# A change to a kernel

A Trainium2 kernel in raw Bass. Each change is traced through the code before it is run; then its result is given, and at the end why.

## The inputs

From the reference program:

~~~python
kernel_name = 'mk_decoder_postln_d1_seqx_r8_6158b8'
~~~

The reference program's inputs, by name, type and shape:

~~~text
x: float32 [32, 64, 128]
ctx_1024: float32 [32, 64, 128]
L0_attn_in_proj_w: float32 [384, 128]
L0_attn_in_proj_b: float32 [384]
L0_attn_out_proj_w: float32 [128, 128]
L0_attn_out_proj_b: float32 [128]
L0_xattn_Wq: float32 [128, 128]
L0_xattn_bq: float32 [128]
L0_xattn_Wk: float32 [128, 128]
L0_xattn_bk: float32 [128]
L0_xattn_Wv: float32 [128, 128]
L0_xattn_bv: float32 [128]
L0_xattn_Wo: float32 [128, 128]
L0_xattn_bo: float32 [128]
L0_ffn_sW1: float32 [1, 128, 512]
L0_ffn_sb1: float32 [1, 512]
L0_ffn_sW2: float32 [1, 512, 128]
L0_ffn_sb2: float32 [1, 128]
L0_ffn_rW1: float32 [15, 128, 256]
L0_ffn_rb1: float32 [15, 256]
L0_ffn_rW2: float32 [15, 256, 128]
L0_ffn_rb2: float32 [15, 128]
L0_ffn_gW: float32 [128, 15]
L0_ffn_gb: float32 [15]
~~~

## The kernel

This version passes the check below. Parts that the changes do not touch are left out, as marked.

~~~python
from contextlib import ExitStack
import concourse.bass as bass
from concourse import mybir
F32 = mybir.dt.float32
I32 = mybir.dt.int32
BF16 = mybir.dt.bfloat16
ALU = mybir.AluOpType
ACT = mybir.ActivationFunctionType
AX_X = mybir.AxisListType.X
P = 128
E = 128
S, B = 32, 64
T = S * B
NG = T // P
# ... lines 15 to 21 stand in the diff
TURN = (8, 12)
EPS = 1e-5
W_Q, W_K, W_V, W_O, X_Q, X_K, X_V, X_O = (i * E for i in range(8))
C_ID = 0
# ... lines 26 to 36 left out
TOPK = 3
EW = FE + 2 * E + 2
# ... lines 39 to 41 left out
NB = 8
NS = 5
XW = E + 2
# ... lines 45 to 48 left out
def build(nc, x_t, x_n, ctx_k, ctx_v, w_pack, c_pack, b_col, b_row, e_w, e_b2, g_w, g_b, k_row, dst_rows, out):
    v_scr = nc.dram_tensor("v_scr", [T, E], F32).ap()
    x1_scr = nc.dram_tensor("x1_scr", [T, E], F32).ap()
    x_srt = nc.dram_tensor("x_srt", [ROWS, XW], F32).ap()
    y_tok = nc.dram_tensor("y_tok", [NT * P + TOPK * T, E], F32).ap()
    with ExitStack() as ctx:
        def sb(name, shape, dt=F32):
            return ctx.enter_context(nc.sbuf_tensor(name, shape, dt))
        def sem(name):
            return ctx.enter_context(nc.semaphore(name))
        psum = ctx.enter_context(nc.psum_tensor("psum", [P, 8 * 512], F32))
        bank = [psum[:, 512 * i:512 * i + 512] for i in range(8)]
        weights = sb("weights", [P, 8 * E])
        consts = sb("consts", [P, C_END])
        bias_cols = sb("bias_cols", [P, 3])
        bias_rows = sb("bias_rows", [P, R_END])
# ... lines 65 to 71 stand in the diff
        ctxT_k = sb("ctxT_k", [P, OCT, 4, P])
        ctxT_v = sb("ctxT_v", [P, OCT, 4, P])
        v_rows = sb("v_rows", [P, NG, E])
        v_blocks = sb("v_blocks", [P, B, E])
# ... lines 76 to 81 left out
        turned_room = sb("turned_room", [P, 2048])
        x1_pre = sb("x1_pre", [P, 2, 4, E])
# ... lines 84 to 117 left out
        logit_max = sb("logit_max", [P, NG])
        logit_sum = sb("logit_sum", [P, NG])
        top_gates = sb("top_gates", [P, 4, 8])
        top_experts = sb("top_experts", [P, 4, 8], mybir.dt.uint32)
        mean_var3 = sb("mean_var3", [P, NG, 2])
        rstd3 = sb("rstd3", [P, NG])
# ... lines 124 to 130 stand in the diff
        x2_pre = x1_pre
        bn3 = probs[:, 2, 0:NG * 6].rearrange("p (g a) -> p g a", g=NG)
        selected = probs[:, 0, 0:4 * TOPK * NE].rearrange("p (a b) -> p a b", b=NE)
        one_hot = probs[:, 0, 256:256 + 4 * TOPK * NE].rearrange("p (g k e) -> p g k e", g=4, k=TOPK)
        gates = probs[:, 1, 0:NG * (NE + 1)].rearrange("p (g e) -> p g e", g=NG)
# ... lines 136 to 138 left out
        x1T_out = x1T_room.rearrange("p (o l c t n) -> p c n l t o", o=OCT, l=4, c=NC, t=16, n=2)
        q_heads2 = q_heads_room.rearrange("p (a b h) -> p a b h", a=2, h=4)
        probs2 = k_heads_room[:, 0:3072].rearrange("p (a b) -> p a b", a=3)
# ... lines 142 to 149 stand in the diff
        ctx_kv_room = k_heads2[:, :, :, :].rearrange("p a o m -> p (a o m)")
        v_pairs_room = v_pairs[:, :, :, :, :].rearrange("p g a b c -> p (g a b c)")
# ... lines 152 to 159 left out
        x_tile = k_heads_room[:, 0:NB * XW].rearrange("p (a b) -> p a b", a=NB)
        o = NB * XW
# ... lines 162 to 166 left out
        ident = consts[:, C_ID:C_ID + P]
# ... lines 168 to 170 left out
        m_h4 = consts[:, C_H4:C_H4 + 4]
# ... lines 172 to 174 left out
        s_prep = sem("s_prep")
# ... lines 176 to 185 left out
        s_k_heads = sem("s_k_heads")
# ... lines 187 to 189 left out
        s_exps = sem("s_exps")
# ... lines 191 to 194 left out
        s_head_out = sem("s_head_out")
        s_attn_proj = sem("s_attn_proj")
        s_ln1 = sem("s_ln1")
        s_rstd1 = sem("s_rstd1")
        s_x1 = sem("s_x1")
# ... lines 200 to 245 left out
        s_ctx_row = sem("s_ctx_row")
# ... lines 247 to 250 left out
        s_x1_turned = sem("s_x1_turned")
        s_x1T = sem("s_x1T")
        s_cq_proj = sem("s_cq_proj")
# ... lines 254 to 259 stand in the diff
        s_exps2 = sem("s_exps2")
        s_inv_sums2 = sem("s_inv_sums2")
# ... lines 262 to 271 left out
        s_x2 = sem("s_x2")
        block = ctx.enter_context(nc.Block())
# ... lines 274 to 280 stand in the diff
            for c in range(NC):
                for k in range(TOPK):
                    if (c + k) % 2 == half:
                        queue.dma_start(routed_y[k][:, 4 * c:4 * c + 4, :],
                                        y_tok[NT * P:NT * P + TOPK * T, :].rearrange("(k p g) e -> k p g e", g=NG, p=P)[k][:, 4 * c:4 * c + 4, :]
# ... lines 286 to 291 left out
        def _(sp):
            sp.dma_start(weights[:, 0:4 * E], w_pack[:, 0:4 * E]).then_inc(s_const, 16)
# ... lines 294 to 296 left out
            sp.dma_start(weights[:, 4 * E:8 * E], w_pack[:, 4 * E:8 * E]).then_inc(s_ctx, 16)
            sp.dma_start(ctxT_k[:, :, :, :], ctx_k).then_inc(s_ctx, 16)
            sp.dma_start(ctxT_v[:, :, :, :], ctx_v).then_inc(s_ctx, 16)
# ... lines 300 to 303 left out
            def v_by_batch(c):
                sp.wait_ge(s_v_stored[c], 16)
                for g in range(4):
                    src = v_scr.rearrange("(b t) e -> t b e", t=S)[:, 16 * c:16 * c + 16, 32 * g:32 * g + 32]
                    sp.dma_start(v_blocks[32 * g:32 * g + 32, 16 * c:16 * c + 16, 32 * g:32 * g + 32],
                                 src).then_inc(s_v_blocks[c], 16)
# ... lines 310 to 318 left out
            for c in range(NC):
                sp.wait_ge(s_x1, 4 * c + 4)
                sp.dma_start(x1_scr.rearrange("(g p) e -> p g e", p=P)[:, 4 * c:4 * c + 4, :],
                             x1_pre[:, c % 2, :, :]).then_inc(s_x1_stored[c % 2], 16)
# ... lines 323 to 329 left out
            sp.wait_ge(s_k_heads2, OCT)
# ... lines 331 to 343 left out
            for t in range(NT):
# ... lines 345 to 348 left out
                if t == 0:
                    sp.wait_ge(s_filled, 16 * (NE + 1))
                    sp.wait_ge(s_scattered, 16 * NG * TOPK)
# ... lines 352 to 365 left out
        def _(pe):
            pe.wait_ge(s_const, 48)
            def proj_v(c):
# ... lines 369 to 371 left out
                for j in range(4):
                    g = 4 * c + j
                    mm = pe.matmul(bank[6 + c % 2][:, E * j:E * j + E], xT[:, P * g:P * g + P], weights[:, W_V:W_V + E],
                                   start=True, stop=True)
                mm.then_inc(s_v_proj, 1)
            bank0_reader = [None]
            def bank0_free():
                if bank0_reader[0]:
                    pe.wait_ge(*bank0_reader[0])
# ... lines 381 to 385 left out
            def proj_k(c):
                if c >= 1:
                    pe.wait_ge(s_k_heads, c)
                pe.matmul(bank[1][:, :], weights[:, W_K:W_K + E], xT[:, 512 * c:512 * c + 512],
                          start=True, stop=True).then_inc(s_k_proj, 1)
            def scores(g):
                c, j = g // 4, g % 4
                pe.wait_ge(s_q_heads, c + 1)
                pe.wait_ge(s_k_heads, c + 1)
                if g >= 2:
                    pe.wait_ge(s_exps, g - 1)
                for b in range(4):
                    o = 128 * j + 32 * b
                    mm = pe.matmul(bank[2 + g % 2][:, 128 * b:128 * b + 128], q_heads[:, c % 2, 4 * j + b, :],
                                   k_heads[:, c % 2, :, o:o + 32], start=(b == 0), stop=False, skip_group_check=True)
                mm.then_inc(s_scores, 1)
# ... lines 402 to 405 left out
            def weighted(g):
                pe.wait_ge(s_probs_turned, g + 1)
                pe.wait_ge(s_v_blocks[g // 4], 64)
# ... lines 409 to 416 stand in the diff
                pe.wait_ge(s_head_out, g + 1)
                if g == 0:
# ... lines 419 to 450 stand in the diff
                    scores(i + 1)
                if i == 0:
                    proj_v(2)
                if i < NG:
# ... lines 455 to 457 left out
                if 3 <= i < NG + 3:
# ... lines 459 to 463 left out
                if i == CTX_STEPS[0]:
                    pe.wait_ge(s_ctx, 48)
                if i in CTX_STEPS:
# ... lines 467 to 474 stand in the diff
                for j in range(4):
                    mm = pe.matmul(bank[4][:, E * j:E * j + E], x1T_room[:, 512 * o + P * j:512 * o + P * j + P],
                                   weights[:, X_Q:X_Q + E], start=True, stop=True)
# ... lines 478 to 484 stand in the diff
                for r in range(2):
                    for a in range(2):
                        for n in range(2):
                            cols = slice(64 * (m + n), 64 * (m + n) + 64)
                            mm = pe.matmul(bank[2 * (p % 2) + a][64 * n:64 * n + 64, 256 * r:256 * r + 256],
                                           k_heads2[64 * a:64 * a + 64, r, o, cols], q_heads2[64 * a:64 * a + 64, o % 2, cols, :],
                                           start=(r == 0), stop=False, skip_group_check=True)
                mm.then_inc(s_scores2, 1)
            def subtract_max2(p):
                pe.wait_ge(s_maxes2, p + 1)
                for k in range(2):
                    mm = pe.matmul(bank[2 * (p % 2) + k], neg_id[:, :], maxes2[:, p % 2, :].unsqueeze(1).unsqueeze(3).broadcast_to([P, 2, B, 4]),
                                   start=False, stop=True, skip_group_check=True)
                mm.then_inc(s_shifted2, 1)
            def weighted2(p):
# ... lines 500 to 504 left out
                for b in range(2):
                    for q in range(4):
                        j = 2 * q + b
                        mm = pe.matmul(bank[6 + p % 2][32 * q:32 * q + 32, 128 * b:128 * b + 128],
# ... lines 509 to 515 stand in the diff
                    pe.wait_ge(*chain_reader[b])
                chain_reader[b] = reader
                return bank[b]
            def orow_turned(c):
                pe.wait_ge(s_out_rows, c + 1)
                bk = chain_bank(c, (s_o_rowsT, c + 1))
                for h in range(2):
                    for n in range(2):
                        j = 2 * n + h
                        r = 512 * h + 256 * n + P * h
                        mm = pe.transpose(bk[:, P * j:P * j + P], out_rows[:, c % 2, r:r + P], ident)
                mm.then_inc(s_o_turned, 1)
            def out_proj2(c):
                bk = chain_bank(c, (s_ln2, 3 * c + 1))
                for j in range(4):
                    mm = pe.matmul(bk[:, E * j:E * j + E], o_rowsT[:, c % 2, P * j:P * j + P], weights[:, X_O:X_O + E],
                                   start=True, stop=True)
                mm.then_inc(s_cross_proj, 1)
            def x2_turned(c):
                pe.wait_ge(s_x2, 4 * c + 4)
                bk = chain_bank(c, (s_x2T, c + 1))
                for j in range(4):
                    mm = pe.transpose(bk[:, P * j:P * j + P], x2[:, 4 * c + j, :], ident)
                mm.then_inc(s_x2_turned, 1)
            def logits(c):
                bk = chain_bank(c, (s_logits_shifted, 3 * c + 1))
                for j in range(4):
                    g = 4 * c + j
                    mm = pe.matmul(bk[:, 16 * j:16 * j + NE], x2T[:, P * g:P * g + P], router_w[:, :], start=True, stop=True)
                mm.then_inc(s_logits, 1)
            def ranks(c):
                pe.wait_ge(s_chosen, c + 1)
                bk = chain_bank(c, (s_slots, 3 * c + 1))
                for j in range(4):
# ... lines 550 to 553 left out
                    mm = pe.matmul(o, ones[:, :], carry[:, c, :], start=False, stop=True)
                mm.then_inc(s_ranks, 1)
            def gates_turned(c):
# ... lines 557 to 561 left out
                for j in range(4):
                    mm = pe.transpose(bank[GATE_BANK[c]][0:NE + 1, P * j:P * j + P], gates[:, 4 * c + j, :], ident)
                mm.then_inc(s_gates_turned, 1)
# ... lines 565 to 571 left out
            def shared_out(c, j):
# ... lines 573 to 582 left out
                mm = pe.matmul(o, gatesT[:, c % 2, P * j:P * j + P], expert_b2[:, :], start=False, stop=True)
                if j == 3:
# ... lines 585 to 591 stand in the diff
            proj_cq(0)
            scores2(0)
            for i in range(STEPS2):
                if 3 <= i < NP + 3:
                    weighted2(i - 3)
                if i % PAIRS == 0 and i // PAIRS + 1 < OCT:
# ... lines 598 to 603 stand in the diff
                    if i == turn:
                        orow_turned(c)
# ... lines 606 to 617 left out
            pe.wait_ge(s_q_row, OCT)
# ... lines 619 to 653 left out
            def tile_turned(t):
# ... lines 655 to 657 left out
                pe.transpose(bank[t % 2][:, 0:P], x_tile[:, t % NB, 0:E], ident).then_inc(s_tile_turned, 1)
            def tile_in(t):
# ... lines 660 to 666 left out
                mm.then_inc(s_tile_psum, 1)
            def tile_out(t):
# ... lines 669 to 674 left out
                mm.then_inc(s_tile_out, 1)
# ... lines 676 to 685 left out
            for c in range(0, NC, 2):
                pe.wait_ge(s_y_loaded[c], 16 * TOPK)
                for k in range(2):
                    mm = pe.matmul(bank[c], ident, routed_y[k][:, 4 * c:4 * c + 4, :].rearrange("p g e -> p (g e)"),
                                   start=(k == 0), stop=(k == 1))
                mm.then_inc(s_y12, 1)
        @block.scalar
        def _(act):
            act.dma_start(consts[:, :], c_pack).then_inc(s_const, 16)
            act.dma_start(bias_cols[:, :], b_col).then_inc(s_const, 16)
# ... lines 696 to 701 left out
            def q_masked(c):
# ... lines 703 to 705 left out
                for h in range(4):
                    a = act.activation(q_heads[:, c % 2, :, 32 * h:32 * h + 32],
                                       bank[0][:, :].rearrange("p (b s) -> p b s", s=S), ACT.Identity,
                                       bias=bias_q_masked[:, h:h + 1], scale=m_hg[:, h:h + 1])
                a.then_inc(s_q_heads, 1)
            def k_masked(c):
# ... lines 712 to 714 left out
                for h in range(4):
                    a = act.activation(k_heads[:, c % 2, h, :], bank[1][:, :], ACT.Identity, bias=bias_k_masked[:, h:h + 1],
                                       scale=m_h4[:, h:h + 1])
                a.then_inc(s_k_heads, 1)
            def exps(g):
# ... lines 720 to 722 left out
                act.activation(probs[:, g % 3, :], bank[2 + g % 2][:, :], ACT.Exp, scale=SCALE1).then_inc(s_exps, 1)
            def u_out(g):
# ... lines 725 to 735 stand in the diff
                act.copy(v_rows[:, 4 * c:4 * c + 4, :].rearrange("p g e -> p (g e)"), bank[6 + c % 2][:, :]).then_inc(s_v_rows, 1)
# ... lines 737 to 742 stand in the diff
                                 bank[6 + c % 2].rearrange("p (l t o n) -> p n l t o", l=4, t=16, o=OCT)[:, n, :, :, :])
                a.then_inc(s_x1T, 1)
            def k_masked2(o):
                act.wait_ge(s_ctx_turned, 2 * o + 1)
                for r in range(2):
                    a = act.activation(k_heads2[:, r, o, :].rearrange("p (m i j) -> p m i j", m=8, i=4),
# ... lines 749 to 755 stand in the diff
                    v_out(NC - 1)
                if i - 2 in CTX_STEPS and CTX_STEPS.index(i - 2) % 2 == 0:
                    k_masked2(CTX_STEPS.index(i - 2) // 2)
                if i % 4 == 0 and i // 4 + 1 < NC:
                    q_masked(i // 4 + 1)
                if i % 4 == 1 and i // 4 + 1 < NC:
# ... lines 762 to 769 stand in the diff
                    act.wait_ge(s_scores2, PAIRS * (o - 1))
                for h in heads:
                    a = act.activation(q_heads2[:, o % 2, :, h].rearrange("p (m t) -> p m t", m=8),
# ... lines 773 to 778 stand in the diff
                    act.wait_ge(s_out_psum, p - 2)
                act.activation(probs2[:, p % 3, :].rearrange("p (t g x) -> p g t x", g=4, x=4),
                               psum[:, 1024 * (p % 2):1024 * (p % 2) + 1024].rearrange("p (g t x) -> p g t x", g=4, x=4),
                               ACT.Exp, scale=SCALE2).then_inc(s_exps2, 1)
            def u2_out(p):
# ... lines 784 to 788 left out
                for b in range(2):
                    a = act.copy(dst[:, b, j, :, :, :],
                                 bank[6 + p % 2][:, 128 * b:128 * b + 128].rearrange("p (h j i) -> p h j i", h=2, j=16))
                a.then_inc(s_out_cols, 1)
            def x2T_out(c):
                act.wait_ge(s_x2_turned, c + 1)
                act.copy(x2T[:, 512 * c:512 * c + 512], bank[CHAIN_BANK[c]]).then_inc(s_x2T, 1)
# ... lines 796 to 798 left out
            def payload(c):
                act.wait_ge(s_x2, 4 * c + 4)
                for k in range(1, TOPK):
                    act.copy(payloads[:, 4 * c:4 * c + 4, k, 0:E], x2[:, 4 * c:4 * c + 4, :]).then_inc(s_payloads, 1)
            def orT_out(c):
# ... lines 804 to 806 left out
                act.copy(o_rowsT[:, c % 2, :], bank[CHAIN_BANK[c]]).then_inc(s_o_rowsT, 1)
            def gates_out(c):
# ... lines 809 to 811 left out
                act.copy(gatesT[:, c % 2, :], bank[GATE_BANK[c]][0:NE + 1, :]).then_inc(s_gatesT, 1)
            def shared_gelu(k):
                for a in range(2):
                    act.wait_ge(s_shared_psum, 2 * k + a + 1)
                    if k >= 2 and a == 0:
# ... lines 817 to 826 stand in the diff
                    exps2(i)
                for c, turn in enumerate(TURN):
# ... lines 829 to 858 left out
            for i in range(NT + 1):
                if i < NT:
# ... lines 861 to 864 left out
                    for a in range(2):
                        ins = act.activation(h_tile[:, t % 2, a, :], bank[2 + t % 2][:, P * a:P * a + P], ACT.Gelu,
                                             bias=stage[:, t % NS, EW - 2 + a:EW - 1 + a])
                    ins.then_inc(s_h_tile, 1)
                if i >= 1:
# ... lines 870 to 873 left out
                    act.activation(y_tile[:, t % NB, :], bank[6 + t % 2][:, 0:E], ACT.Copy,
                                   scale=x_tile[:, t % NB, E:E + 1]).then_inc(s_y_tile, 1)
# ... lines 876 to 878 left out
            for c in range(NC):
                act.wait_ge(s_rstd3, 4 * c + 4)
                for g in range(4 * c, 4 * c + (4 if c < NC - 1 else 2)):
                    ins = act.activation(acc[:, g, :], acc[:, g, :], ACT.Identity, bias=nmean3[:, g:g + 1],
                                         scale=rstd3[:, g:g + 1])
                ins.then_inc(s_final, 1)
# ... lines 885 to 888 left out
        def _(dve):
            dve.memset(v_blocks[:, 0:B // 2, :].rearrange("p b e -> p (b e)"), 0.0).then_inc(s_v_zero, 1)
# ... lines 891 to 900 stand in the diff
                                        ALU.mult, ALU.add)
            ins.then_inc(s_k_heads, 1)
            def ctx_out(i):
                o, h = i // 2, i % 2
# ... lines 905 to 918 stand in the diff
                o, h = i // 2, i % 2
                dve.wait_ge(s_ctx_row, i + 1)
                if o >= 2:
                    if h == 0:
                        dve.wait_ge(s_k_heads2, o - 1)
                    else:
                        dve.wait_ge(s_v_pairs, PAIRS * (o - 1))
                dve.transpose((kT, v_turned)[h][:, o % 2, :], ctx_row[:, h, :]).then_inc(s_ctx_turned, 1)
# ... lines 927 to 933 left out
            def row_sum(g):
                dve.wait_ge(s_exps, g + 1)
# ... lines 936 to 941 left out
            def turn(g):
                dve.wait_ge(s_probs, g + 1)
# ... lines 944 to 950 stand in the diff
                    dve.wait_ge(s_x1_stored[c % 2], 16 * (c // 2))
# ... lines 952 to 957 stand in the diff
                ins.then_inc(s_ln1, 1)
                dve.wait_ge(s_ln1, 3 * (c + 1) - 1)
                for j in range(4):
                    ins = dve.bn_aggr(mean_var1[:, c % 2, j, :], bn1[:, c % 2, j, :])
                ins.then_inc(s_ln1, 1)
            def ln1_apply(c):
                dve.wait_ge(s_rstd1, 2 * (c + 1))
# ... lines 965 to 971 stand in the diff
                    row_sum(i - 1)
                if i + 1 < NG:
                    row_max(i + 1)
                if 2 <= i < NG + 2:
                    turn(i - 2)
                if i == CTX_STEPS[0]:
                    dve.wait_ge(s_bias_rows, 16)
                if i in CTX_STEPS:
# ... lines 980 to 991 stand in the diff
                    dve.wait_ge(s_q_turned, o)
                dve.tensor_tensor(q_row.rearrange("p (j h d) -> p j h d", j=16, h=4),
                                  bank[4].rearrange("p (h j d) -> p j h d", h=4, j=16),
                                  bias_rows[:, R_XQ:R_XQ + E].rearrange("p (j d) -> p j d", d=D).unsqueeze(2)
# ... lines 996 to 1004 stand in the diff
                    dve.wait_ge(s_o_turned, o - 1)
                for h in range(2):
                    half = slice(512 * h, 512 * h + 512)
                    ins = dve.transpose(out_rows[:, o % 2, half].rearrange("p (n j d) -> p j n d", n=4, j=16),
                                        out_cols[:, o % 2, half].rearrange("p (j n d) -> p j n d", n=4, j=16))
                ins.then_inc(s_out_rows, 1)
# ... lines 1011 to 1026 left out
            def ln2_stats(c):
# ... lines 1028 to 1034 left out
                for j in range(4):
                    ins = dve.bn_stats(bn2[:, c % 2, j, :], x2_pre[:, c % 2, j, :])
                ins.then_inc(s_ln2, 1)
# ... lines 1038 to 1040 left out
                ins.then_inc(s_ln2, 1)
            def ln2_apply(c):
                dve.wait_ge(s_rstd2, 2 * (c + 1))
                for j in range(4):
                    dve.tensor_scalar(x2[:, 4 * c + j, :], x2_pre[:, c % 2, j, :], mean_var2[:, c % 2, j, 0:1],
                                      rstd2[:, c % 2, j:j + 1], ALU.subtract, ALU.mult).then_inc(s_x2, 1)
            step = [0]
            def routed(ins):
                step[0] += 1
                ins.then_inc(s_routed, 1)
# ... lines 1051 to 1082 left out
            def route_slots(c):
# ... lines 1084 to 1094 left out
                dve.tensor_copy(payloads[:, 4 * c:4 * c + 4, :, E], top_gates[:, 0:4, 0:TOPK]).then_inc(s_slots, 1)
# ... lines 1096 to 1106 left out
            dve.wait_ge(s_head_psum, NG)
            dve.tensor_copy(payloads[:, :, :, E + 1].bitcast(I32),
                            result_rows[:, 0:NG * TOPK].rearrange("p (g k) -> p g k", k=TOPK)).then_inc(s_router_ready, 1)
            dve.wait_ge(s_router_ready, 5)
            def shared_result(c):
                dve.wait_ge(s_shared_out, c + 1)
                dve.scalar_tensor_tensor(out=acc[:, 4 * c:4 * c + 4, :],
                                         in0=x2[:, 4 * c:4 * c + 4, :], scalar=2.0,
                                         in1=bank[4].rearrange("p (g e) -> p g e", e=E),
                                         op0=ALU.mult, op1=ALU.add).then_inc(s_acc, 1)
            for i in range(STEPS2):
# ... lines 1118 to 1123 stand in the diff
                if i + 1 < NP:
                    head_max(i + 1)
# ... lines 1126 to 1131 stand in the diff
                if i == turn + 1:
                    ln2_stats(0)
                if i == turn + 2:
# ... lines 1135 to 1194 left out
            def tile_rows(first):
# ... lines 1196 to 1198 left out
                dve.tensor_tensor(y_rows[:, first:first + n], x_tile[:, first % NB:first % NB + n, E + 1].bitcast(I32),
                                  result_rows[:, NG * TOPK + first:NG * TOPK + first + n], ALU.max).then_inc(s_y_rows, 1)
# ... lines 1201 to 1215 left out
            def third_added(c):
                dve.wait_ge(s_y_loaded[c], 16 * TOPK)
# ... lines 1218 to 1220 left out
            def sum_stats(c):
# ... lines 1222 to 1232 left out
                ins.then_inc(s_ln3, 1)
# ... lines 1234 to 1236 left out
                ins.then_inc(s_ln3, 1)
# ... lines 1238 to 1249 left out
            ins.then_inc(s_y_sum, 1)
        @block.gpsimd
        def _(pool):
            pool.memset(v_blocks[:, B // 2:B, :].rearrange("p b e -> p (b e)"), 0.0).then_inc(s_v_zero, 1)
# ... lines 1254 to 1256 left out
            pool.tensor_tensor(x_rows[:, :, :], x_rows[:, :, :],
                               bias_rows[:, R_BO:R_BO + E].unsqueeze(1).broadcast_to([P, NG, E]), ALU.add).then_inc(s_x_biased, 1)
            def normalise(g):
                pool.wait_ge(s_inv_sums, 2 * (g + 1))
                pool.tensor_tensor(probs[:, g % 3, :].rearrange("p (a t) -> p a t", t=S),
                                   probs[:, g % 3, :].rearrange("p (a t) -> p a t", t=S),
                                   inv_sums[:, g % 2, :].unsqueeze(2).broadcast_to([P, 16, S]), ALU.mult).then_inc(s_probs, 1)
# ... lines 1264 to 1268 left out
            def v_apart(p):
                o, k, m = p // PAIRS, p % PAIRS // 2, p % 2
                pool.wait_ge(s_ctx_turned, 2 * o + 2)
                src = v_turned[:, o % 2, :].rearrange("p (k d h j m) -> p k m j h d", k=2, d=D, h=2, j=8)[:, k, m, :, :, :]
                for n in range(2):
                    ins = pool.tensor_scalar(v_pairs[:, p, :, n, :].rearrange("p j (h d) -> p j h d", d=D), src,
                                             m_n2[:, n:n + 1], None, ALU.mult)
                ins.then_inc(s_v_pairs, 1)
            def normalise2(p):
                pool.wait_ge(s_inv_sums2, 2 * (p + 1))
                pool.tensor_tensor(probs2[:, p % 3, :].rearrange("p (t h) -> p t h", t=B),
                                   probs2[:, p % 3, :].rearrange("p (t h) -> p t h", t=B),
                                   inv_sums2[:, p % 2, :].unsqueeze(2).broadcast_to([P, B, 16]), ALU.mult).then_inc(s_probs2, 1)
# ... lines 1282 to 1285 left out
            def rsqrt2(c):
                pool.wait_ge(s_ln2, 3 * (c + 1))
# ... lines 1288 to 1300 stand in the diff
                    g, k = n // TOPK, n % TOPK
                    if n % 12 == 0 or n == first:
                        pool.wait_ge(s_slots, 3 * (g // 4) + 3)
                        pool.wait_ge(s_payloads, 2 * (g // 4) + 2)
                    pool.indirect_dma_start(out=x_srt, out_offset=bass.IndirectOffsetOnAxis(
                        ap=slot[:, n:n + 1], axis=0), in_=payloads[:, g, k, :], in_offset=None).then_inc(s_scattered, 16)
            for c in range(NC):
                x1_biased(c)
# ... lines 1309 to 1314 stand in the diff
                    rsqrt2(1)
            scatter(0, 12)
# ... lines 1317 to 1320 left out
            for t in range(NT):
                pool.wait_ge(s_y_tile, t + 1)
                pool.wait_ge(s_y_rows, t // 4 + 1)
                pool.indirect_dma_start(out=y_tok, out_offset=bass.IndirectOffsetOnAxis(
                    ap=y_rows[:, t:t + 1].bitcast(mybir.dt.uint32), axis=0),
                    in_=y_tile[:, t % NB, :], in_offset=None).then_inc(s_y_scattered[t % NB], 16)
            def two_added(c):
                pool.wait_ge(s_y_loaded[c], 16 * TOPK)
# ... lines 1329 to 1331 left out
            for c in range(NC):
# ... lines 1333 to 1338 left out
                pool.tensor_scalar(nm, mean_var3[:, 4 * c:4 * c + 4, 0], -1.0, None, ALU.mult).then_inc(s_rstd3, 1)
# ... lines 1340 to 1342 left out
                pool.tensor_tensor(nm, nm, r, ALU.mult).then_inc(s_rstd3, 1)
def layout(inputs):
    import numpy as np
    def f(name):
        return np.asarray(inputs[name])
    x, c = f("x"), f("ctx_1024")
    p = np.arange(P)
    w_in = f("L0_attn_in_proj_w").T
    a = {}
    a["x_t"] = x.transpose(2, 1, 0).reshape(E, T)
    a["x_n"] = x.transpose(1, 0, 2).reshape(NG, P, E).transpose(1, 0, 2)
    tok = c.reshape(PAIRS, OCT, 2, 4, 4, 4, E)
# ... lines 1355 to 1361 stand in the diff
        + [(p // 64 == n)[:, None] for n in range(2)] + [((p // 32) % 2 == r)[:, None] for r in range(2)]
# ... lines 1363 to 1369 stand in the diff
    w2 = np.concatenate([f("L0_ffn_rW2"), f("L0_ffn_sW2").reshape(2, FE, E)])
    w2 = w2.reshape(NX, 2, P, E).transpose(0, 2, 1, 3).reshape(NX, P, 2 * E)
    b1 = np.concatenate([f("L0_ffn_rb1"), f("L0_ffn_sb1").reshape(2, FE)]).reshape(NX, 2, P).transpose(0, 2, 1)
    a["e_w"] = np.concatenate([w1, w2, b1], axis=2)
    a["e_b2"] = np.concatenate([f("L0_ffn_rb2"), f("L0_ffn_sb2")])
    a["g_w"] = f("L0_ffn_gW")
    a["g_b"] = f("L0_ffn_gb")
    e, t = np.arange(NE), np.arange(TABLE)
    a["k_row"] = np.concatenate([e, ROOM * e, t, P * t, P * np.arange(T // P),
                                 (e[None, :] <= e[:, None]).ravel()]).astype(np.float32)
    rows = NT * P + np.arange(TOPK)[None, None, :] * T + np.arange(NG)[None, :, None] + NG * p[:, None, None]
    a["dst_rows"] = np.concatenate([rows.reshape(P, NG * TOPK), P * t[None, :] + p[:, None]], axis=1).astype(np.int32)
# ... lines 1382 to 1394 left out
~~~

## The check

Each version is built for the chip and then run in the instruction-level simulator with its race detector on. The run must end, and the outputs must be finite and agree with the reference within bounds. A version can fail by a data race, a semaphore race, a deadlock, NaN or inf, wrong values, a read of memory that it has not written, or a refusal by the build. The simulator fills memory that was never written with NaN and refuses most reads of bytes that still belong to an earlier tile.

## Change 1, to the kernel above

~~~diff
--- before.py
+++ after.py
@@ -15,7 +15,6 @@
 NC = 4
 D = 8
 NP = NG
-STEPS1 = NG + 8
 STEPS2 = NP + 3
 OCT = 4
 PAIRS = 4
@@ -65,7 +64,6 @@
         neg_id = sb("neg_id", [P, P], BF16)
         bias_k_masked = sb("bias_k_masked", [P, 4])
         bias_q_masked = sb("bias_q_masked", [P, 4])
-        w_out_masked = sb("w_out_masked", [P, 4, E])
         minus_half = sb("minus_half", [P, 4])
         xT = sb("xT", [P, T])
         x_rows = sb("x_rows", [P, NG, E])
@@ -124,7 +122,7 @@
         nmean3 = slot[:, 0:NG].bitcast(F32)
         x1 = x_rows
         probs_turned = turned_room[:, 0:1024].rearrange("p (a b) -> p a b", a=2)
-        head_out = turned_room[:, 1024:2048].rearrange("p (a b) -> p a b", a=2)
+        head_out = turned_room[:, 1024:1024 + 2 * P].rearrange("p (a b) -> p a b", a=2)
         q_heads_room = q_heads[:, :, :, :].rearrange("p a b c -> p (a b c)")
         k_heads_room = k_heads[:, :, :, :].rearrange("p a b c -> p (a b c)")
         v_blocks_room = v_blocks[:, :, :].rearrange("p b e -> p (b e)")
@@ -142,8 +140,9 @@
         o_rowsT = k_heads_room[:, 3072:4096].rearrange("p (a b) -> p a b", a=2)
         out_cols = turned_room[:, :].rearrange("p (a b) -> p a b", a=2)
         out_rows = v_rows[:, :, :].rearrange("p g e -> p (g e)").rearrange("p (a b) -> p a b", a=2)
-        q_row = ctxT_v[:, 0, :, :].rearrange("p a b -> p (a b)")
-        qT = ctxT_v[:, 1:3, :, :].rearrange("p c a b -> p c (a b)")
+        o = NG * TOPK * XW
+        q_row = v_blocks_room[:, o:o + 512]
+        qT = v_blocks_room[:, o + 512:o + 1536].rearrange("p (a b) -> p a b", a=2)
         payloads = v_blocks_room[:, 0:NG * TOPK * XW].rearrange("p (g k e) -> p g k e", g=NG, k=TOPK)
         x2 = payloads[:, :, 0, 0:E]
         acc = x_rows
@@ -254,6 +253,8 @@
         s_q_row = sem("s_q_row")
         s_q_turned = sem("s_q_turned")
         s_q_heads2 = sem("s_q_heads2")
+        s_q_first = sem("s_q_first")
+        s_q_first_v = sem("s_q_first_v")
         s_scores2 = sem("s_scores2")
         s_maxes2 = sem("s_maxes2")
         s_shifted2 = sem("s_shifted2")
@@ -274,7 +275,12 @@
         SP = mybir.EngineType.SP
         SCALE1 = float(D) ** -0.5
         SCALE2 = float(E) ** -0.5
-        CTX_STEPS = (1, 2, 3, 5, 6, 7, 9, 10)
+        CTX_STEPS = (1, 2, 5, 6)
+        V_STEPS = (4, 5, 8, 9)
+        CTX_EARLY = 5
+        LAST_BANK = (7, 1, 2, 3)
+        CTX_STEPS2 = (1, 2, 3)
+        V_STEPS2 = (4, 5, 6, 7)
         CHAIN_BANK = (5, 5, 6, 7)
         GATE_BANK = (4, 5, 5, 5)
         def reload_y(queue, half):
@@ -409,8 +415,11 @@
                 if g >= 2:
                     pe.wait_ge(s_head_out, g - 1)
                 for b in range(4):
-                    mm = pe.matmul(bank[4 + g % 2][:, 128 * b:128 * b + 128], v_blocks[:, 4 * g + b, :],
-                                   probs_turned[:, g % 2, 128 * b:128 * b + 128], start=True, stop=True)
+                    for h in range(4):
+                        o = 128 * b + 32 * h
+                        mm = pe.matmul(bank[4 + g % 2][32 * h:32 * h + 32, 32 * b:32 * b + 32],
+                                       v_blocks[:, 4 * g + b, h:E:4], probs_turned[:, g % 2, o:o + 32],
+                                       start=True, stop=True)
                 mm.then_inc(s_head_psum, 1)
             def out_proj(g):
                 c, j = g // 4, g % 4
@@ -419,32 +428,39 @@
                     pe.wait_ge(s_v_rows, NC)
                 if j == 0 and c >= 2:
                     pe.wait_ge(s_x1T, c - 1)
-                u = head_out[:, g % 2, :].rearrange("p (h t) -> p h t", h=4)
-                for h in range(4):
-                    mm = pe.matmul(bank[6 + c % 2][:, E * j:E * j + E], u[:, h, :], w_out_masked[:, h, :],
-                                   start=(h == 0), stop=(h == 3))
-                mm.then_inc(s_attn_proj, 1)
+                pe.matmul(bank[6 + c % 2][:, E * j:E * j + E], head_out[:, g % 2, :], weights[:, W_O:W_O + E],
+                          start=True, stop=True).then_inc(s_attn_proj, 1)
             def proj_ctx(i):
                 o, h = i // 2, i % 2
-                bank0_free()
-                bank0_reader[0] = (s_ctx_row, i + 1)
+                bk = bank[0]
+                if i < CTX_EARLY - 1:
+                    bank0_free()
+                    bank0_reader[0] = (s_ctx_row, i + 1)
+                else:
+                    bk = bank[5]
+                    if i == CTX_EARLY - 1:
+                        pe.wait_ge(s_head_out, NG)
+                    else:
+                        pe.wait_ge(s_ctx_row, i)
                 src = (ctxT_k, ctxT_v)[h]
                 w = (X_K, X_V)[h]
                 for j in range(4):
-                    mm = pe.matmul(bank[0][:, E * j:E * j + E], src[:, o, j, :], weights[:, w:w + E], start=True, stop=True)
+                    mm = pe.matmul(bk[:, E * j:E * j + E], src[:, o, j, :], weights[:, w:w + E], start=True, stop=True)
                 mm.then_inc(s_ctx_proj, 1)
             def x1_turned(c):
-                pe.wait_ge(s_x1, 4 * c + 4)
-                for j in range(4):
-                    mm = pe.transpose(bank[6 + c % 2][:, P * j:P * j + P], x1_pre[:, c % 2, j, :], ident)
-                mm.then_inc(s_x1_turned, 1)
+                for j in range(4):
+                    pe.wait_ge(s_x1, 4 * c + j + 1)
+                    bk = bank[LAST_BANK[j] if c == NC - 1 else 6 + c % 2]
+                    mm = pe.transpose(bk[:, P * j:P * j + P], x1_pre[:, c % 2, j, :], ident)
+                    if j == 3 or c == NC - 1:
+                        mm.then_inc(s_x1_turned, 1)
             pe.wait_ge(s_xT[0], 16)
             proj_q(0)
             proj_k(0)
             proj_v(0)
             proj_v(1)
-            pe.wait_ge(s_prep, 3)
-            for i in range(STEPS1):
+            pe.wait_ge(s_prep, 2)
+            for i in range(NG + 4):
                 if i == 0:
                     scores(0)
                 if i + 1 < NG:
@@ -467,8 +483,13 @@
                     proj_ctx(CTX_STEPS.index(i))
                 if 4 <= i < NG + 4:
                     out_proj(i - 4)
-                if i >= 10 and i % 4 == 2:
+                if 10 <= i < NG and i % 4 == 2:
                     x1_turned(i // 4 - 2)
+            proj_ctx(CTX_EARLY - 1)
+            x1_turned(NC - 2)
+            pe.wait_ge(s_k_heads, NC)
+            pe.wait_ge(s_exps, NG)
+            x1_turned(NC - 1)
             def proj_cq(o):
                 if o >= 1:
                     pe.wait_ge(s_q_row, o)
@@ -478,7 +499,11 @@
                 mm.then_inc(s_cq_proj, 1)
             def scores2(p):
                 o, m = p // PAIRS, 2 * (p % PAIRS)
-                pe.wait_ge(s_q_heads2, o + 1)
+                if o == 0:
+                    pe.wait_ge(s_q_first, 1 if p == 0 else 2)
+                    pe.wait_ge(s_q_first_v, 1 if p == 0 else 2)
+                else:
+                    pe.wait_ge(s_q_heads2, o)
                 pe.wait_ge(s_k_heads2, o + 1)
                 if p >= 2:
                     pe.wait_ge(s_exps2, p - 1)
@@ -509,7 +534,7 @@
                                        v_pairs[:, p, j, :, :].rearrange("p a b -> p (a b)"), pr[:, :, j, :],
                                        start=True, stop=True)
                 mm.then_inc(s_out_psum, 1)
-            chain_reader = {}
+            chain_reader = {5: (s_ctx_row, 2 * OCT)}
             def chain_bank(c, reader):
                 b = CHAIN_BANK[c]
                 if b in chain_reader:
@@ -585,7 +610,7 @@
                     mm.then_inc(s_shared_out, 1)
             pe.wait_ge(s_q_heads, NC)
             pe.wait_ge(s_k_heads, NC)
-            pe.wait_ge(s_ctx_row, 2 * NC)
+            pe.wait_ge(s_ctx_row, CTX_EARLY - 1)
             pe.wait_ge(s_exps, NG)
             pe.wait_ge(s_head_out, NG)
             pe.wait_ge(s_x1T, NC)
@@ -598,6 +623,8 @@
                     proj_cq(i // PAIRS + 1)
                 if i + 1 < NP:
                     scores2(i + 1)
+                if i in CTX_STEPS2:
+                    proj_ctx(CTX_EARLY + CTX_STEPS2.index(i))
                 if i < NP:
                     subtract_max2(i)
                 for c, turn in enumerate(TURN):
@@ -725,11 +752,11 @@
                 act.wait_ge(s_head_psum, g + 1)
                 if g >= 2:
                     act.wait_ge(s_attn_proj, g - 1)
-                act.activation(head_out[:, g % 2, :].rearrange("p (h b s) -> p b h s", h=4, b=4),
-                               bank[4 + g % 2][:, :].rearrange("p (b h s) -> p b h s", b=4, h=4), ACT.Identity, bias=bias_cols[:, 2:3]).then_inc(s_head_out, 1)
+                act.activation(head_out[:, g % 2, :], bank[4 + g % 2][:, 0:P], ACT.Identity,
+                               bias=bias_cols[:, 2:3]).then_inc(s_head_out, 1)
             act.wait_ge(s_const, 48)
             act.mul(neg_id[:, :], ident, -1.0).then_inc(s_prep, 1)
-            act.wait_ge(s_prep, 3)
+            act.wait_ge(s_prep, 2)
             q_masked(0)
             def v_out(c):
                 act.wait_ge(s_v_proj, c + 1)
@@ -737,6 +764,13 @@
             for c in range(NC - 1):
                 v_out(c)
             def x1T_by_octet(c):
+                if c == NC - 1:
+                    for j in range(4):
+                        act.wait_ge(s_x1_turned, c + j + 1)
+                        a = act.copy(x1T_out[:, c, :, j, :, :],
+                                     bank[LAST_BANK[j]][:, P * j:P * j + P].rearrange("p (t o n) -> p n t o", t=16, o=OCT))
+                    a.then_inc(s_x1T, 1)
+                    return
                 act.wait_ge(s_x1_turned, c + 1)
                 for n in range(2):
                     a = act.copy(x1T_out[:, c, n, :, :, :],
@@ -749,7 +783,7 @@
                                        kT[:, o % 2, :].rearrange("p (j i m) -> p m i j", j=16, i=4), ACT.Copy,
                                        scale=m_par[:, r:r + 1])
                 a.then_inc(s_k_heads2, 1)
-            for i in range(STEPS1):
+            for i in range(NG + 3):
                 if i < NG:
                     exps(i)
                 if i == 0:
@@ -762,8 +796,11 @@
                     k_masked(i // 4 + 1)
                 if 3 <= i < NG + 3:
                     u_out(i - 3)
-                if i >= 10 and i % 4 == 2:
+                if 10 <= i < NG and i % 4 == 2:
                     x1T_by_octet(i // 4 - 2)
+            x1T_by_octet(NC - 2)
+            x1T_by_octet(NC - 1)
+            k_masked2(CTX_EARLY // 2)
             def q_masked2(o, heads):
                 act.wait_ge(s_q_turned, o + 1)
                 if o >= 2:
@@ -773,6 +810,12 @@
                                        qT[:, o % 2, :].rearrange("p (t m) -> p m t", m=8), ACT.Copy, scale=m_h4[:, h:h + 1])
                 if h == 3:
                     a.then_inc(s_q_heads2, 1)
+            def q_masked_first(ms):
+                act.wait_ge(s_q_turned, 1)
+                for h in range(2):
+                    a = act.activation(q_heads2[:, 0, 64 * ms.start:64 * ms.stop, h].rearrange("p (m t) -> p m t", t=B),
+                                       qT[:, 0, :].rearrange("p (t m) -> p m t", m=8)[:, ms, :], ACT.Copy, scale=m_h4[:, h:h + 1])
+                a.then_inc(s_q_first, 1)
             def exps2(p):
                 act.wait_ge(s_shifted2, p + 1)
                 if p >= 3:
@@ -817,10 +860,13 @@
                         act.wait_ge(s_shared_out, k // 2)
                     act.activation(h_shared[:, k % 2, a, :], bank[2 * (k % 2) + a], ACT.Gelu,
                                    bias=expert_w[:, NE + k % 2, EW - 2 + a:EW - 1 + a]).then_inc(s_h_shared, 1)
-            q_masked2(0, range(4))
+            q_masked_first(slice(0, 2))
+            q_masked_first(slice(2, 8))
             for i in range(STEPS2):
                 if 3 <= i < NP + 3:
                     u2_out(i - 3)
+                if i - 2 in CTX_STEPS2 and CTX_STEPS2.index(i - 2) == 1:
+                    k_masked2(OCT - 1)
                 if i % PAIRS in (1, 2) and i // PAIRS + 1 < OCT:
                     q_masked2(i // PAIRS + 1, range(2 * (i % PAIRS) - 2, 2 * (i % PAIRS)))
                 if i < NP:
@@ -891,10 +937,7 @@
             dve.wait_ge(s_const, 48)
             dve.tensor_scalar(bias_q_masked[:, :], m_hg, bias_cols[:, 0:1], None, ALU.mult)
             dve.tensor_scalar(bias_k_masked[:, :], m_h4, bias_cols[:, 1:2], None, ALU.mult).then_inc(s_prep, 1)
-            for h in range(4):
-                ins = dve.tensor_scalar(w_out_masked[:, h, :], weights[:, W_O:W_O + E], m_h4[:, h:h + 1], None, ALU.mult)
-            ins.then_inc(s_prep, 1)
-            dve.wait_ge(s_prep, 3)
+            dve.wait_ge(s_prep, 2)
             dve.wait_ge(s_k_proj, 1)
             for h in range(4):
                 ins = dve.tensor_scalar(k_heads[:, 0, h, :], bank[1][:, :], m_h4[:, h:h + 1], bias_k_masked[:, h:h + 1],
@@ -905,14 +948,15 @@
                 dve.wait_ge(s_ctx_proj, i + 1)
                 if i >= 2:
                     dve.wait_ge(s_ctx_turned, i - 1)
+                bk = bank[0] if i < CTX_EARLY - 1 else bank[5]
                 if h == 0:
                     dve.tensor_tensor(ctx_row[:, 0, :].rearrange("p (j h d) -> p j h d", j=16, h=4),
-                                      bank[0].rearrange("p (h j d) -> p j h d", h=4, j=16),
+                                      bk.rearrange("p (h j d) -> p j h d", h=4, j=16),
                                       bias_rows[:, R_XK:R_XK + E].rearrange("p (j d) -> p j d", d=D).unsqueeze(2)
                                       .broadcast_to([P, 16, 4, D]), ALU.add).then_inc(s_ctx_row, 1)
                 else:
                     dve.tensor_tensor(ctx_row[:, 1, :].rearrange("p (k d j) -> p k d j", k=2, d=D),
-                                      bank[0].rearrange("p (k j d) -> p k d j", k=2, d=D),
+                                      bk.rearrange("p (k j d) -> p k d j", k=2, d=D),
                                       bias_rows[:, R_XV:R_XV + 2 * E].rearrange("p (j d) -> p d j", d=D).unsqueeze(1)
                                       .broadcast_to([P, 2, D, 32]), ALU.add).then_inc(s_ctx_row, 1)
             def ctx_turned(i):
@@ -944,7 +988,7 @@
                 if g >= 2:
                     dve.wait_ge(s_head_psum, g - 1)
                 dve.transpose(probs_turned[:, g % 2, :], probs[:, g % 3, :]).then_inc(s_probs_turned, 1)
-            def ln1_stats(c):
+            def ln1_added(c):
                 dve.wait_ge(s_attn_proj, 4 * c + 4)
                 if c >= 2:
                     dve.wait_ge(s_x1, 4 * (c - 1))
@@ -952,6 +996,7 @@
                     dve.wait_ge(s_x1_turned, c - 1)
                 dve.tensor_tensor(x1_pre[:, c % 2, :, :].rearrange("p g e -> p (g e)"), bank[6 + c % 2][:, :],
                                   x_rows[:, 4 * c:4 * c + 4, :].rearrange("p g e -> p (g e)"), ALU.add).then_inc(s_ln1, 1)
+            def ln1_stats(c):
                 dve.wait_ge(s_ln1, 3 * (c + 1) - 2)
                 for j in range(4):
                     ins = dve.bn_stats(bn1[:, c % 2, j, :], x1_pre[:, c % 2, j, :])
@@ -965,7 +1010,7 @@
                 for j in range(4):
                     dve.tensor_scalar(x1_pre[:, c % 2, j, :], x1_pre[:, c % 2, j, :], mean_var1[:, c % 2, j, 0:1],
                                       rstd1[:, c % 2, j:j + 1], ALU.subtract, ALU.mult).then_inc(s_x1, 1)
-            for i in range(STEPS1):
+            for i in range(NG + 2):
                 if i == 0:
                     row_max(0)
                 if 1 <= i < NG + 1:
@@ -980,12 +1025,19 @@
                     ctx_out(CTX_STEPS.index(i))
                 if i - 1 in CTX_STEPS:
                     ctx_turned(CTX_STEPS.index(i - 1))
-                if i >= 8 and i % 4 == 0 and i // 4 - 2 < NC - 1:
-                    ln1_stats(i // 4 - 2)
-                if i == NG + 3:
-                    ln1_stats(NC - 1)
-                if i >= 9 and i % 4 == 1 and i // 4 - 2 < NC:
+                if i >= 8 and i % 4 == 0:
+                    ln1_added(i // 4 - 2)
+                    if i < NG:
+                        ln1_stats(i // 4 - 2)
+                if 9 <= i < NG and i % 4 == 1:
                     ln1_apply(i // 4 - 2)
+            ln1_stats(NC - 2)
+            ln1_added(NC - 1)
+            ln1_stats(NC - 1)
+            ln1_apply(NC - 2)
+            ln1_apply(NC - 1)
+            ctx_out(CTX_EARLY - 1)
+            ctx_turned(CTX_EARLY - 1)
             def q_out(o):
                 dve.wait_ge(s_cq_proj, o + 1)
                 if o >= 1:
@@ -996,9 +1048,19 @@
                                   .broadcast_to([P, 16, 4, D]), ALU.add).then_inc(s_q_row, 1)
             def q_turned(o):
                 dve.wait_ge(s_q_row, o + 1)
-                if o >= 2:
-                    dve.wait_ge(s_q_heads2, o - 1)
+                if o == 2:
+                    dve.wait_ge(s_q_first, 2)
+                    dve.wait_ge(s_q_first_v, 2)
+                if o == 3:
+                    dve.wait_ge(s_q_heads2, 1)
                 dve.transpose(qT[:, o % 2, :], q_row).then_inc(s_q_turned, 1)
+            def q_masked_first(ms):
+                dve.wait_ge(s_q_turned, 1)
+                for h in range(2, 4):
+                    ins = dve.tensor_scalar(q_heads2[:, 0, 64 * ms.start:64 * ms.stop, h].rearrange("p (m t) -> p m t", t=B),
+                                            qT[:, 0, :].rearrange("p (t m) -> p m t", m=8)[:, ms, :], m_h4[:, h:h + 1],
+                                            None, ALU.mult)
+                ins.then_inc(s_q_first_v, 1)
             def o_turned(o):
                 dve.wait_ge(s_out_cols, PAIRS * (o + 1))
                 if o >= 2:
@@ -1118,6 +1180,8 @@
                 if i == 0:
                     q_out(0)
                     q_turned(0)
+                    q_masked_first(slice(0, 2))
+                    q_masked_first(slice(2, 8))
                     head_max(0)
                 if 1 <= i < NP + 1:
                     head_sum(i - 1)
@@ -1126,6 +1190,10 @@
                 if i % PAIRS == 0 and i // PAIRS + 1 < OCT:
                     q_out(i // PAIRS + 1)
                     q_turned(i // PAIRS + 1)
+                if i in CTX_STEPS2:
+                    ctx_out(CTX_EARLY + CTX_STEPS2.index(i))
+                if i - 1 in CTX_STEPS2:
+                    ctx_turned(CTX_EARLY + CTX_STEPS2.index(i - 1))
                 if i >= 7 and i % PAIRS == 3:
                     o_turned(i // PAIRS - 1)
                 turn = TURN[0]
@@ -1288,13 +1356,13 @@
                 pool.tensor_scalar(rstd2[:, c % 2, :], mean_var2[:, c % 2, :, 1], EPS, None, ALU.add).then_inc(s_rstd2, 1)
                 pool.wait_ge(s_rstd2, 2 * (c + 1) - 1)
                 pool.tensor_tensor(rstd2[:, c % 2, :], rstd2[:, c % 2, :], minus_half[:, :], ALU.pow).then_inc(s_rstd2, 1)
-            for i in range(1, NG + 4):
-                if i <= NG:
-                    normalise(i - 1)
+            for i in range(1, NG + 1):
+                normalise(i - 1)
                 if i >= 8 and i % 4 == 0:
                     rsqrt1(i // 4 - 2)
-                if 4 <= i:
-                    v_apart(i - 4)
+                if i in V_STEPS:
+                    for k in range(2):
+                        v_apart(2 * V_STEPS.index(i) + k)
             rsqrt1(NC - 1)
             def scatter(first, count):
                 for n in range(first, first + count):
@@ -1309,6 +1377,9 @@
             for i in range(1, STEPS2):
                 if i <= NP:
                     normalise2(i - 1)
+                if i in V_STEPS2:
+                    for k in range(2):
+                        v_apart(8 + 2 * V_STEPS2.index(i) + k)
                 if i - 1 == TURN[0]:
                     rsqrt2(0)
                 if i == TURN[0] + 6:
@@ -1355,7 +1426,9 @@
     a["ctx_k"] = tok.transpose(6, 1, 4, 3, 5, 0, 2).reshape(E, OCT, 4, P)
     tok = c.reshape(2, 2, OCT, 2, 16, 2, 2, E)
     a["ctx_v"] = tok.transpose(7, 2, 0, 6, 3, 5, 4, 1).reshape(E, OCT, 4, P)
-    a["w_pack"] = np.concatenate([w_in, f("L0_attn_out_proj_w").T, f("L0_xattn_Wq"), f("L0_xattn_Wk"),
+    w_v = w_in[:, 2 * E:3 * E].reshape(E, 4, 4, D).transpose(0, 1, 3, 2).reshape(E, E)
+    w_o = f("L0_attn_out_proj_w").T.reshape(4, 4, D, E).transpose(1, 0, 2, 3).reshape(E, E)
+    a["w_pack"] = np.concatenate([w_in[:, 0:2 * E], w_v, w_o, f("L0_xattn_Wq"), f("L0_xattn_Wk"),
                                   f("L0_xattn_Wv"), f("L0_xattn_Wo")], axis=1)
     a["c_pack"] = np.concatenate(
         [np.eye(P)] + [(p // 32 == g)[:, None] for g in range(4)] + [((p // 8) % 4 == h)[:, None] for h in range(4)]
@@ -1363,7 +1436,7 @@
         + [p[:, None] < p[None, :]],
         axis=1).astype(np.float32)
     bi = f("L0_attn_in_proj_b")
-    a["b_col"] = np.stack([bi[0:E], bi[E:2 * E], bi[2 * E:3 * E]], axis=1)
+    a["b_col"] = np.stack([bi[0:E], bi[E:2 * E], bi[2 * E:3 * E].reshape(4, 4, D).transpose(1, 0, 2).ravel()], axis=1)
     a["b_row"] = np.concatenate([f("L0_attn_out_proj_b"), f("L0_xattn_bq"), f("L0_xattn_bk"), f("L0_xattn_bo"),
                                  f("L0_xattn_bv"), f("L0_xattn_bv")])
     w1 = np.concatenate([f("L0_ffn_rW1"), f("L0_ffn_sW1").reshape(E, 2, FE).transpose(1, 0, 2)])
~~~

### Trace

1. Hunks in diff order.
 - STEPS1 and `w_out_masked` go; `head_out` shrinks to two slots of 128 columns.
 - `q_row`/`qT` move from `ctxT_v` to the tail of `v_blocks_room`.
 - `s_q_first` and `s_q_first_v` are new; the step tables change, and `CTX_EARLY` = 5.
 - `weighted` becomes 16 small matmuls per group; `out_proj` becomes one matmul.
 - `proj_ctx` splits between banks 0 and 5; the last `x1_turned` uses banks 7, 1, 2, 3.
 - PE, ACT, DVE and Pool loop bounds are shortened, with tails written out; `s_prep` falls from 3 to 2.
 - Octet-0 query masking is shared by ACT and DVE.
 - `ln1_added` is split from `ln1_stats`.
 - Three context projections and eight `v_apart` calls move into the second loop.
 - The host permutes W_v, W_o and the V bias.

2. Does the permutation give the same attention? Score rows are 32a+t (mask `m_hg`) and columns 128b+32h+s (mask `m_h4`, `(p // 8) % 4 == h`), so the head is 4a+h. The 32x32 turn gives rows 32a+s, columns 128b+32h+t. `reshape(E, 4, 4, D).transpose(0, 1, 3, 2)` puts V at column 32a+4d+h, so `v_blocks[:, 4 * g + b, h:E:4]` selects 32 columns ordered (a,d) for that h. `v_by_batch` still cuts on 32-column blocks, which are a-blocks, and the remaining blocks are zeroed. Output row is 32h+8a+d, column 32b+t. `w_o` via `transpose(1, 0, 2, 3)` has rows (h,a,d), and the bias has the same order. All three agree.

3. Is the small matmul legal and complete? Stationary is [128,32], moving [128,32], output partitions 32h to 32h+31. The Trainium skill's PSUM page says `first_mm` clears bits, not data, over bank times written quadrants. Each piece is its own start-and-stop group, so a later start in the quadrant loses no partial sum. Four quadrants by 128 columns fill `bank[4 + g % 2][:, 0:P]`, exactly what `u_out` reads. Reuse waits for `s_head_out` g-1. `weights[:, W_O...]` lies in the first `weights` load, covered by `s_const` 48.

4. `s_prep`: ACT's `neg_id` gives 1 and DVE's `bias_k_masked` gives 1. The three printed waits become 2, so the sum is reached.

5. Does the new `q_row` fit, and who used those bytes? NG*TOPK*XW = 16*3*130 = 6240; 6240+1536 = 7776, under 64*128 = 8192. Payloads end at 6240. The range falls in V blocks 48 to 60, last read by `weighted(12..15)`. `q_out(0)` waits on `s_cq_proj` 1, raised by a later PE matmul; the skill's TensorE page says matmuls complete in program order. The old V DMAs completed before those reads. The later `o = NB * XW` resets `o` before its next printed use.

6. Context counts. PE steps 1,2,5,6 make indices 0..3 on bank 0. Index 4 follows the loop on bank 5 after `s_head_out` 16, so both last readers of banks 4/5 are done. Indices 5,6,7 come at phase-two steps 1,2,3, waiting `s_ctx_row` 5,6,7; each means the previous bank-5 read is over. `scores2(0)` reuses bank 0 after `s_ctx_row` 4, its last context reader, and `s_q_heads` 4, the last bank-0 reader. The first chain use of bank 5 waits (`s_ctx_row`, 8).

7. Does `ctx_turned` stall? Index 4 needs `s_k_heads2` 1; ACT supplies 2 in its loop (steps 3 and 7). Index 5 needs `s_v_pairs` 4 and index 7 needs 8; Pool made eight at steps 4,5,8,9, needing `s_ctx_turned` 2 and 4, reached at DVE steps 3 and 7. Index 6 needs `s_k_heads2` 2. ACT's `k_masked2(2)` needs 5, produced at DVE's tail; `k_masked2(3)` at step 4 needs 7, produced at DVE step 3. Pool's steps 4 and 6 need 6 and 8, produced at DVE steps 2 and 4. No cycle appears: PE step 3 issues `scores2(4)` needing `s_exps2` 3 and `s_q_heads2` 1, both from ACT step 2.

8. Layer-norm tail. `ln1_added` at DVE steps 8,12,16; stats for 0 and 1 in place. `s_ln1` is 6 before step 16 and 7 after it. `ln1_stats(2)` waits 7 and ends at 9; `ln1_added(3)` makes 10; its stats wait 10, then 11, and finish at 12. `ln1_added(3)` waits `s_x1` 8, while `ln1_apply(1)` ran at step 13. PE reaches `out_proj(15)` at step 19 before it waits for `x1_turned(2)`, so DVE's wait for `s_attn_proj` 16 is met. `out_proj(12)` at step 16 needs `s_x1T` 2, given by ACT step 14.

9. Last turn. `s_x1_turned` is 3 after c=2, then 4,5,6,7; ACT waits `c + j + 1` = 4..7. Bank 7 was emptied by `ln1_added(3)` before `s_x1` 13; bank 1 by `s_k_heads` 4; banks 2/3 by `s_exps` 16. ACT reads bank 7 while PE writes 1, so banks differ. The destination `x1T_out[:, c, :, j, :, :]` is [P,2,16,4], matching source n,t,o. `s_x1T` ends at 4, and PE waits for it before `scores2` reuses banks 1..3.

10. Shared masking. Shapes are [P,2,64] and [P,6,64] on both engines. `scores2(0)` reads columns 0..127, covered by count 1 on both semaphores; p=1..3 wait 2. Is the interleaving a race? ACT writes h=0,1 and DVE h=2,3 of an innermost dimension of 4: disjoint fp32 words, no byte in common. `m_h4` is a constant. The previous readers of `q_heads_room` finished before `s_cq_proj`, which precedes `s_q_turned` 1. `s_q_heads2` now counts from octet 1: `scores2` waits o, giving 1..3. `q_turned(2)` reuses qT slot 0 after both counts are 2; `q_turned(3)` reuses slot 1 after `s_q_heads2` 1. `q_masked2(2)` overwrites slot 0 after `s_scores2` 4.

11. Could later data overwrite late context? `ctxT_v` is now read until proj 7, and its printed aliases were removed. SP's `wait_ge(s_k_heads2, OCT)` guards loads whose destinations are left out; that wait proves K of octet 3 was projected, while V of octet 3 is projected afterwards, and this was equally its guarantee under the old index order. Whether any target touches `ctxT_v`, or a left-out line waits on `s_q_heads2` at 4, cannot be settled here.

12. No failing access or unmet count appears. The riskiest new access is the two-engine write of `q_heads2`; it closes on disjoint words and on `pe.wait_ge(s_q_first_v, 1 if p == 0 else 2)` beside its twin. The remaining risk sits in left-out aliases. The forecast is a pass.

Verdict before the run: it passes the check (chance of passing: 85 in 100).

### Result

The version passed the check. It also gave the right result on a Trainium2 chip.

## Why change 1 passed

A near version failed with a data race:

~~~text
RaceCondition: Single-core race (core 0)
WRITE(ctxT_v) without proper synchronization with prior op READ(ctxT_v) which is PE instruction #447, but this WRITE is only synchronized with PE instructions through #436.
Prior Instruction I-1455 :  PE Matmult wait:S[s_ctx_row]>=5 out=[dt.float32@psum_set+2560:[[4096, 128], [1, 128]]] in=[dt.float32@weights_set+768:[[1024, 128], [1, 128]], dt.float32@ctxT_v_set+1024:[[2048, 128], [1, 128]]] start_tensor_calc=True stop_tensor_calc=True tile_size=(128, 128) tile_position=(0, 0) 
[cut]
~~~

From that version to this one:

~~~diff
--- before.py
+++ after.py
@@ -141,6 +141,7 @@
         out_cols = turned_room[:, :].rearrange("p (a b) -> p a b", a=2)
         out_rows = v_rows[:, :, :].rearrange("p g e -> p (g e)").rearrange("p (a b) -> p a b", a=2)
-        q_row = ctxT_v[:, 0, :, :].rearrange("p a b -> p (a b)")
-        qT = ctxT_v[:, 1:3, :, :].rearrange("p c a b -> p c (a b)")
+        o = NG * TOPK * XW
+        q_row = v_blocks_room[:, o:o + 512]
+        qT = v_blocks_room[:, o + 512:o + 1536].rearrange("p (a b) -> p a b", a=2)
         payloads = v_blocks_room[:, 0:NG * TOPK * XW].rearrange("p (g k e) -> p g k e", g=NG, k=TOPK)
         x2 = payloads[:, :, 0, 0:E]
~~~

The change delays three context projections into the second loop: `proj_ctx(CTX_EARLY + CTX_STEPS2.index(i))` for i in 1, 2, 3, that is indices 5, 6 and 7. Indices 5 and 7 have h = 1 and read `ctxT_v[:, o, j, :]` for octets 2 and 3. The cross-attention queries keep their place: `q_out(0)`, `q_turned(0)`, `q_out(1)` and `q_turned(1)` run at DVE step 0 as before, and so now come ahead of those three projections.

In the near version `q_row` and `qT` still lay in `ctxT_v`, with `qT = ctxT_v[:, 1:3, :, :]`. The message names a PE matmul waiting `s_ctx_row` >= 5, with its operand at `ctxT_v_set+1024`. An octet holds 4*128 = 512 elements, so that is octet 2, j = 0: index 5. Octet 2 is `qT` slot 1, so the unnamed writer is likely `q_turned(1)`'s transpose; its waits cover PE only through #436, before read #447.

The line that keeps this version right is `qT = v_blocks_room[:, o + 512:o + 1536].rearrange("p (a b) -> p a b", a=2)`; `q_row`, which lay in octet 0, moves with it. The range 6240 to 7776 holds V blocks last read by `weighted`, before the PE matmuls that raise `s_cq_proj`, and lies past `payloads`. The rule comes from the message: a write must be synchronized with earlier reads of the same bytes.

The trace in hindsight. Steps 5 and 11 carry the real cause: step 5 proves the new room idle, and step 11 notes that `ctxT_v` is read until projection 7 with its printed aliases removed. Neither works out that octet 2 would have collided with `qT` slot 1.

Step 11 is wrong to leave V of octet 3 outside SP's wait: DVE runs `ctx_out(7)`, which waits `s_ctx_proj` 8, before `ctx_turned(6)`, whose count the last `k_masked2` needs, so `s_k_heads2` 4 proves that projection 7 is done too. This holds under the old index order as well, so its "equally" is true.

The doubts in step 11 about left-out load targets and left-out `s_q_heads2` waits rested on unprinted lines; the simulator run found no race or deadlock there, and the chip run gave the right result.

To carry over. When reads of a buffer are moved later into a phase where aliases of that buffer are written, work out which slice each delayed read touches, and check that the alias writer waits for it or has moved to idle bytes.
